# A change to a kernel

A Trainium2 kernel in raw Bass. Each change is traced through the code before it is run; then its result is given, and at the end why.

## The inputs

From the reference program:

~~~python
kernel_name = 'mk_conv_attn_hybrid_d4_conv_nchw256_r4_8990c9'
~~~

The reference program's inputs, by name, type and shape:

~~~text
x: float32 [32, 64, 16, 16]
L0_conv_dw0_w: float32 [64, 1, 3, 3]
L0_conv_dw0_s: float32 [64]
L0_conv_dw0_b: float32 [64]
L0_conv_f0_w1: float32 [128, 64, 1, 1]
L0_conv_f0_s1: float32 [128]
L0_conv_f0_b1: float32 [128]
L0_conv_f0_w2: float32 [64, 128, 1, 1]
L0_conv_f0_s2: float32 [64]
L0_conv_f0_b2: float32 [64]
L0_conv_wq: float32 [64, 64]
L0_conv_wkv: float32 [128, 64]
L0_conv_pos: float32 [1, 49, 64]
L0_conv_scale_p: float32 [1, 1, 64]
L0_conv_dwc_w: float32 [16, 1, 5, 5]
L0_conv_dwc_b: float32 [16]
L0_conv_proj_w: float32 [64, 64]
L0_conv_proj_b: float32 [64]
L0_conv_dw1_w: float32 [64, 1, 3, 3]
L0_conv_dw1_s: float32 [64]
L0_conv_dw1_b: float32 [64]
L0_conv_f1_w1: float32 [128, 64, 1, 1]
L0_conv_f1_s1: float32 [128]
L0_conv_f1_b1: float32 [128]
L0_conv_f1_w2: float32 [64, 128, 1, 1]
L0_conv_f1_s2: float32 [64]
L0_conv_f1_b2: float32 [64]
L1_conv_fc1_w: float32 [16, 64]
L1_conv_ln_g: float32 [16]
L1_conv_ln_b: float32 [16]
L1_conv_fc2_w: float32 [64, 16]
L1_conv_x_weight: float32 [1]
L2_attn_W_x: float32 [128, 64]
L2_attn_b_x: float32 [128]
L2_attn_W_slice: float32 [16, 16]
L2_attn_b_slice: float32 [16]
L2_attn_W_temp: float32 [1, 16]
L2_attn_b_temp: float32 [1]
L2_attn_W_out: float32 [64, 128]
L2_attn_b_out: float32 [64]
L2_ffn_U_i: float32 [64, 64]
L2_ffn_V_i: float32 [64, 64]
L2_ffn_b_i: float32 [64]
L2_ffn_U_f: float32 [64, 64]
L2_ffn_V_f: float32 [64, 64]
L2_ffn_b_f: float32 [64]
L2_ffn_U_c: float32 [64, 64]
L2_ffn_V_c: float32 [64, 64]
L2_ffn_b_c: float32 [64]
L2_ffn_U_o: float32 [64, 64]
L2_ffn_V_o: float32 [64, 64]
L2_ffn_b_o: float32 [64]
L3_attn_q_weight: float32 [64, 64]
L3_ffn_gate_w: float32 [64, 16]
L3_ffn_gate_b: float32 [16]
L3_ffn_w1: float32 [16, 64, 128]
L3_ffn_w2: float32 [16, 64, 128]
L3_ffn_w3: float32 [16, 128, 64]
~~~

## The kernel

This version passes the check below. Parts that the changes do not touch are left out, as marked.

~~~python
from contextlib import ExitStack
import numpy as np
import concourse.bass as bass
from concourse import mybir
ALU = mybir.AluOpType
ACT = mybir.ActivationFunctionType
AXX = mybir.AxisListType.X
F32 = mybir.dt.float32
F16 = mybir.dt.float16
BF16 = mybir.dt.bfloat16
P = 128
C = 64
B = 32
HB = B // 2
# ... lines 15 to 17 left out
TW = 512
# ... lines 19 to 30 left out
LAYOUT = {
    "conv0": dict(ident=128, dw0_w=9, dw0_s=1, dw0_b=1, f0_w1=256, f0_s1=1, f0_b1=1, f0_w2=256, f0_s2=1,
                  f0_b2=1),
    "attn": dict(wq=128, wk=128, wv=128, scale=128, pos=128, toep=16 * 128, dwc_b=1, proj=128, proj_b=1,
                 headmask=128, headind=8, slots=2),
    "rest": dict(dw1_w=9, dw1_s=1, dw1_b=1, f1_w1=256, f1_s1=1, f1_b1=1, f1_w2=256, f1_s2=1, f1_b2=1,
                 center=128, mean=128, pair=128, fold=128, group16=128, fc1=32, ln_g=32, ln_b=32, fc2=128,
                 x_weight=1, eps5=1, lstm_half=1, w_x=256, b_x=1, b_x_row=256, w_slice=128, b_slice=1, w_temp=128, b_temp=1,
# ... lines 39 to 62 left out
def conv_ffn_stage(nc, m, layer, out, stats=None):
# ... lines 64 to 67 left out
    with ExitStack() as c:
# ... lines 69 to 139 left out
        def _(act):
# ... lines 141 to 147 left out
            with act.Fori(0, TILES // 2) as i:
                for k in range(2):
# ... lines 150 to 152 left out
                    act.activation(y[:, k, :], m.bank[k][:], ACT.Identity, bias=dw_b[:, 0:1]).then_inc(y_ready, 1)
                for k in range(2):
                    t = 2 * i + k
                    for h in range(2):
                        act.wait_ge(up_done, 2 * t + h + 1)
                        act.activation(hid[:, k, h, :], m.bank[2 + 2 * k + h][:], ACT.Relu, bias=b1[:, 0:1],
                                       scale=s1[:, 0:1]).then_inc(hid_ready, 1)
                for k in range(2):
                    t = 2 * i + k
                    act.wait_ge(down_done, t + 1)
                    act.activation(branch[:, k, :], m.bank[6 + k][:], ACT.Identity, bias=b2[:, 0:1],
                                   scale=s2[:, 0:1]).then_inc(branch_ready, 1)
        @block.vector
        def _(dve):
# ... lines 167 to 175 left out
            for q in range(9):
                dve.tensor_scalar(diag[:, q, :], p["ident"], taps[:, q:q + 1], None, ALU.mult)\
# ... lines 178 to 195 left out
def attention_stage(nc, m, x2):
# ... lines 197 to 201 left out
    with ExitStack() as c:
# ... lines 203 to 208 left out
        bias = sb("bias", [P, 1])
# ... lines 210 to 222 left out
        names = ("ready0 act_ready0 zeroed ind xw_ready qkv_done base_ready sqa_ready cube_ready s2_ready "
                 "sqb_ready s6_ready root_ready inv_ready factor_ready kq_ready v_ready kv_done kvm_ready "
# ... lines 225 to 228 left out
        bank = m.bank
# ... lines 230 to 233 left out
        def _(pool):
            pool.sem_inc(s["out_ready"], 1)
            pool.memset(xw[:], 0.0).then_inc(s["zeroed"], 1)
            pool.memset(valz[:], 0.0).then_inc(s["zeroed"], 1)
            pool.wait_ge(s["zeroed"], 2)
# ... lines 239 to 257 left out
        def _(pe):
# ... lines 259 to 275 left out
            def kv_and_turn(i, n):
# ... lines 277 to 282 left out
                pe.transpose(bank[5][:, 0:P], kq[:, g % 2, 1, u * P:(u + 1) * P], p["ident"])\
# ... lines 284 to 294 left out
            pe.wait_ge(s["inv_ready"], 4)
# ... lines 296 to 299 left out
            with pe.Fori(0, TILES // 2) as i:
# ... lines 301 to 324 left out
                for j, (u0, nu) in enumerate(chunks):
                    for u in range(nu):
                        mm = pe.transpose(bank[yt_bank[j]][:, u * P:(u + 1) * P], ysum[:, u0 + u, :], p["ident"])
# ... lines 328 to 336 left out
        def _(act):
# ... lines 338 to 341 left out
            act.activation(sc[:, 0, :], p["scale"], ACT.Abs).then_inc(s["act_ready0"], 1)
            act.wait_ge(s["act_ready0"], 1)
            act.activation(sc[:, 1, :], sc[:, 0, :], ACT.Exp, scale=-1.0).then_inc(s["act_ready0"], 1)
            act.wait_ge(s["act_ready0"], 2)
            act.activation(sc[:, 2, :], sc[:, 1, :], ACT.Ln, bias=1.0).then_inc(s["act_ready0"], 1)
            act.activation(sc[:, 3, :], p["scale"], ACT.Relu).then_inc(s["act_ready0"], 1)
            act.wait_ge(s["ready0"], 1)
            act.activation(bias[:], bank[7][:, 0:1], ACT.Identity, bias=p["proj_b"][:, 0:1])\
               .then_inc(s["act_ready0"], 1)
            act.activation(sc[:, 0, 0:1], sc[:, 3, 0:1], ACT.Sqrt).then_inc(s["act_ready0"], 1)
# ... lines 352 to 372 left out
            def root(i, g):
                act.wait_ge(s["s2_ready"], 6 * i + g + 1)
                act.wait_ge(s["s6_ready"], 6 * i + g + 1)
                act.activation(roots[:], norms[:], ACT.Sqrt).then_inc(s["root_ready"], 1)
            act.wait_ge(s["ind"], U)
            with act.Fori(0, TILES // 2) as i:
# ... lines 379 to 398 left out
                for j, (u0, nu) in enumerate(chunks):
                    act.wait_ge(s["proj_done"], 5 * i + j + 1)
                    act.activation(proj[:, u0 * P:(u0 + nu) * P], bank[proj_bank[j]][:, 0:nu * P], ACT.Identity,
                                   bias=bias[:, 0:1]).then_inc(s["proj_ready"], 1)
        @block.vector
        def _(dve):
# ... lines 405 to 409 left out
            dve.tensor_tensor(inv_sc[:], sc[:, 2, :], sc[:, 3, :], ALU.add).then_inc(s["inv_ready"], 1)
            dve.wait_ge(s["inv_ready"], 1)
            dve.reciprocal(inv_sc[:], inv_sc[:]).then_inc(s["inv_ready"], 1)
            dve.wait_ge(s["inv_ready"], 2)
            dve.tensor_tensor(wq[:], p["wq"], inv_sc[:], ALU.mult)
            dve.tensor_tensor(wk[:], p["wk"], inv_sc[:], ALU.mult)
            dve.tensor_tensor(pos[:], p["pos"], inv_sc[:], ALU.mult).then_inc(s["inv_ready"], 1)
            dve.tensor_scalar(floor[:], inv_sc[:], 1e-6, None, ALU.mult).then_inc(s["inv_ready"], 1)
            dve.wait_ge(s["inv_ready"], 4)
# ... lines 419 to 422 left out
            def base_of(i, g):
# ... lines 424 to 427 left out
                dve.tensor_tensor(b[:, 0], kps, over3(pos[:]), ALU.add).then_inc(s["inv_ready"], 1)
                dve.scalar_tensor_tensor(b[:, 1], qps, 0.0, over3(floor[:]), ALU.max, ALU.add)
                dve.wait_ge(s["inv_ready"], 6 * i + g + 5)
# ... lines 431 to 440 left out
            def normalise(i, g):
                dve.wait_ge(s["root_ready"], 6 * i + g + 1)
                dve.reciprocal(factor[:, 0, :], roots[:, 1, :]).then_inc(s["factor_ready"], 1)
# ... lines 444 to 464 left out
            def divide(i, g):
# ... lines 466 to 469 left out
                dve.reciprocal(den[:, 1], den[:, 0]).then_inc(s["den_ready"], 1)
# ... lines 471 to 501 left out
def whiten_stage(nc, m):
    p = m.par
    with ExitStack() as c:
# ... lines 505 to 525 left out
        ga, bias = sb("ga", [P, HB]), sb("bias", [P, HB])
        mat = sb("mat", [P, 4, P])
        names = ("dve_step act_step st_ready pair_done var_ready std_ready sums_ready fold_done mu_ready xm_done "
                 "xv_ready fc1_done hvar_ready hstd_ready hrelu_ready turn_done ht_ready fc2_done sig_ready "
                 "centre_ready xc_ready xt_done xt_ready gram_done tile_gram mask_ready folded trace_in trace_done "
# ... lines 531 to 534 left out
        bank = m.bank
        @block.tensor
        def _(pe):
            pe.sem_inc(s["app_done"], 1)
            pe.sem_inc(s["tile_gram"], 1)
            pe.sem_inc(s["xt_done"], 1)
# ... lines 541 to 548 left out
            pe.transpose(bank[2][0:2 * HD, 0:HB], h[:, 7, :], p["ident"][0:HB, 0:HB]).then_inc(s["turn_done"], 1)
# ... lines 550 to 553 left out
            with pe.Fori(0, TILES // 2) as i:
                for k in range(2):
# ... lines 556 to 558 left out
                    for q in range(4):
                        mm = pe.transpose(bank[5 + k][:, q * P:(q + 1) * P], xc[:, k, q * P:(q + 1) * P], p["ident"])
                    mm.then_inc(s["xt_done"], 1)
# ... lines 562 to 592 left out
        def _(act):
            act.sem_inc(s["xc_ready"], 4)
            act.wait_ge(s["var_ready"], 1)
            act.activation(a[:], gvar[:], ACT.Sqrt).then_inc(s["std_ready"], 1)
            act.wait_ge(s["xm_done"], 1)
            act.activation(scal[:, 0:1], bank[3][:, 0:1], ACT.Sqrt).then_inc(s["scale_ready"], 1)
            act.wait_ge(s["hvar_ready"], 1)
            act.activation(hs[:, 2, :], hs[:, 1, :], ACT.Sqrt).then_inc(s["hstd_ready"], 1)
# ... lines 601 to 604 left out
            with act.Fori(0, TILES // 2) as i:
                for k in range(2):
                    t = 2 * i + k
                    act.wait_ge(s["xt_done"], 2 * i + 1)
                    for q in range(2):
                        n = 2 * t + q
                        act.activation(xc[:, k, q * HW:(q + 1) * HW], m.xa[:, bass.ds(n * HW, HW)], ACT.Identity,
                                       scale=a[:, bass.ds(n, 1)], bias=bc[:, bass.ds(n, 1)])\
                           .then_inc(s["xc_ready"], 1)
        @block.vector
        def _(dve):
# ... lines 616 to 637 left out
            dve.wait_ge(s["std_ready"], 1)
            link(dve.reciprocal(a[:], a[:]))
# ... lines 640 to 663 left out
            link(dve.reciprocal(hs[:, 3, :], hs[:, 2, :]))
# ... lines 665 to 670 left out
            with dve.Fori(0, TILES // 2) as i:
                for k in range(2):
                    t = 2 * i + k
                    dve.wait_ge(s["xt_done"], t + 2)
# ... lines 675 to 677 left out
            link(dve.reciprocal(scal[:, 3:4], scal[:, 0:1]))
# ... lines 679 to 692 left out
            link(dve.scalar_tensor_tensor(sigma[:], p["ident"], 1.0 / (B * HW), sigma[:], ALU.mult, ALU.add))
            link(dve.tensor_tensor(pw[:, 3, :], sigma[:], p["ident"], ALU.mult))
            dve.tensor_reduce(sums[:, 2:3], pw[:, 3, :], AXX, ALU.add).then_inc(s["trace_in"], 1)
            dve.wait_ge(s["trace_done"], 1)
            link(dve.reciprocal(scal[:, 6:7], bank[1][:, 0:1]))
            link(dve.tensor_scalar(sigma[:], sigma[:], scal[:, 6:7], None, ALU.mult))
            link(dve.tensor_scalar(pw[:, 3, :], sigma[:], 1.5, None, ALU.mult))
            dve.scalar_tensor_tensor(pw[:, 0, :], p["ident"], -0.5, pw[:, 3, :], ALU.mult, ALU.add)\
# ... lines 701 to 711 left out
            link(dve.tensor_tensor(bias[:], gate[:], b[:], ALU.mult))
            dve.wait_ge(s["wb_done"], 1)
            link(dve.tensor_tensor(bias[:], bias[:], bank[0][:, 0:HB], ALU.add))
            dve.sem_inc(s["b_ready"], 1)
            def matrix(n, k):
                dve.tensor_scalar(mat[:, k, :], wP[:], a[:, bass.ds(n, 1)], None, ALU.mult).then_inc(s["scaled"], 1)
                dve.wait_ge(s["scaled"], n + 1)
                dve.scalar_tensor_tensor(mat[:, k, :], p["ident"], ga[:, bass.ds(n, 1)], mat[:, k, :],
                                         ALU.mult, ALU.add).then_inc(s["mat_ready"], 1)
            dve.wait_ge(s["wp_ready"], 1)
            with dve.Fori(0, HB // 4) as i:
# ... lines 723 to 725 left out
                for k in range(4):
# ... lines 727 to 729 left out
                    dve.scalar_tensor_tensor(x, bank[k + 1][:, 0:HW], bias[:, bass.ds(n, 1)], x, ALU.add, ALU.add)\
                       .then_inc(s["out_ready"], 1)
def slice_attention_stage(nc, m):
    p = m.par
    LOG_NEG_LOG_EPS = float(np.log(-np.log(np.float32(1e-6)), dtype=np.float32))
    with ExitStack() as c:
        def sb(name, shape, dt=F32):
            return c.enter_context(nc.sbuf_tensor(f"sl_{name}", shape, dt))
        b_slice = sb("b_slice", [P, 1])
        sq, std, xn = sb("sq", [P, 2, TW]), sb("std", [P, 2, TW]), sb("xn", [P, 2, TW])
        xps = sb("xps", [P, 2, TW])
        clip, logit = sb("clip", [P, 2, TW]), sb("logit", [P, 2, TW])
        negmax = sb("negmax", [P, 2, 2])
        ex = sb("ex", [P, 2, 2, TW])
        tot, f = sb("tot", [P, 2, 4]), sb("f", [P, 4, 4])
# ... lines 745 to 752 stand in the diff
        block = c.enter_context(nc.Block())
        bank = m.bank
        XP, LG, TM = (4, 7), (2, 0), (3, 1)
        @block.tensor
        def _(pe):
            pe.sem_inc(s["xpt_done"], 1)
            pe.sem_inc(s["gt_done"], 1)
            pe.sem_inc(s["o_done"], 1)
            pe.sem_inc(s["lt_done"], 1)
            with pe.Fori(0, TILES // 2) as i:
                pe.wait_ge(s["out_ready"], 2 * i + 1)
                pe.wait_ge(s["logit_ready"], 4 * i + 1)
                for k in range(2):
                    pe.matmul(bank[k][:], p["center"], tile_of(m.xa, 2 * i + k), start=True, stop=True)\
                      .then_inc(s["centred"], 1)
                for k in range(2):
                    pe.wait_ge(s["sq_ready"], 2 * i + k + 1)
                    pe.matmul(bank[2 + k][:], p["mean"], sq[:, k, :], start=True, stop=True)\
                      .then_inc(s["var_done"], 1)
                for k in range(2):
                    t = 2 * i + k
                    pe.wait_ge(s["xn_ready"], 2 * i + 2)
                    for h in range(2):
                        pe.wait_ge(s["xps_ready"], 2 * t + 1)
                        pe.wait_ge(s["gtm_ready"], 2 * i + 1)
                        pe.wait_ge(s["bm_ready"], 2 * i + 1)
                        pe.matmul(bank[XP[h]][:], p["w_x"][:, h * P:(h + 1) * P], xn[:, k, :],
                                  start=True, stop=True).then_inc(s["xp_done"], 1)
                    pe.wait_ge(s["xpt_ready"], 2 * t + 1)
                    pe.wait_ge(s["et_ready"], 4 * i + 1)
                    for q in range(4):
                        mm = pe.matmul(bank[5 + q // 2][:, (q % 2) * 2 * P:(q % 2 + 1) * 2 * P],
                                       xn[:, k, q * P:(q + 1) * P], p["w_x"], start=True, stop=True)
                        if q % 2:
                            mm.then_inc(s["xpt_done"], 1)
                    for h in range(2):
                        pe.wait_ge(s["xps_ready"], 2 * t + h + 2)
                        pe.wait_ge(s["logit_ready"], 2 * t + 1)
                        pe.matmul(bank[TM[h]][:], p["w_temp"], xps[:, h, :], start=True, stop=True)
                        pe.matmul(bank[LG[h]][:], p["w_slice"], xps[:, h, :], start=True, stop=True)\
                          .then_inc(s["lt_done"], 1)
                for k in range(2):
                    t = 2 * i + k
                    pe.wait_ge(s["xpt_ready"], 4 * i + 5)
                    pe.wait_ge(s["et_ready"], 2 * t + 1)
                    for h in range(2):
                        pe.wait_ge(s["ex_ready"], 4 * t + 2 * h + 3)
                        for q in range(4):
                            mm = pe.transpose(bank[5 + h][:, q * P:(q + 1) * P], ex[:, k, h, q * P:(q + 1) * P],
                                              p["ident"])
                        mm.then_inc(s["et_done"], 1)
# ... lines 804 to 813 left out
                    pe.wait_ge(s["bm_ready"], t + 1)
                    for n in range(4):
                        mm = pe.matmul(bank[7][:, n * P:(n + 1) * P], gtm[:, n, :],
                                       p["w_out"][:, (n // 2) * P:(n // 2 + 1) * P], start=True, stop=True)
                    mm.then_inc(s["b_done"], 1)
                    pe.wait_ge(s["bm_ready"], t + 2)
                    pe.wait_ge(s["out_ready"], t + 1)
                    pe.wait_ge(s["logit_ready"], 4 * i + 5)
                    for b in range(2):
                        for h in range(2):
                            mm = pe.matmul(bank[2][:, b * HW:(b + 1) * HW], bm[:, 2 * h + b, :],
                                           ex[:, k, h, b * HW:(b + 1) * HW], start=(h == 0), stop=(h == 1))
                    mm.then_inc(s["o_done"], 1)
        @block.scalar
        def _(act):
# ... lines 829 to 835 stand in the diff
                    act.wait_ge(s["centred"], 2 * i + k + 1)
# ... lines 837 to 844 stand in the diff
                        act.wait_ge(s["xp_done"], 2 * t + h + 1)
# ... lines 846 to 851 stand in the diff
                        for b in range(2):
                            act.activation(ex[:, k, h, b * HW:(b + 1) * HW], logit[:, h, b * HW:(b + 1) * HW],
                                           ACT.Exp, bias=negmax[:, h, b:b + 1],
                                           accum_out=tot[:, k, 2 * h + b:2 * h + b + 1]).then_inc(s["ex_ready"], 1)
                for k in range(2):
                    t = 2 * i + k
                    for h in range(2):
                        act.wait_ge(s["et_done"], 2 * t + h + 1)
                        act.wait_ge(s["gt_done"], t + 1)
                        act.activation(et[:, h, :], bank[5 + h][:], ACT.Copy).then_inc(s["et_ready"], 1)
        @block.vector
        def _(dve):
            dve.sem_inc(s["xpt_ready"], 1)
            dve.sem_inc(s["bm_ready"], 1)
            dve.sem_inc(s["gtm_ready"], 1)
            dve.sem_inc(s["logit_ready"], 1)
            dve.sem_inc(s["out_ready"], 1)
            dve.tensor_scalar(b_slice[:], p["b_slice"], LOG_NEG_LOG_EPS, None, ALU.subtract).then_inc(s["bs_ready"], 1)
            dve.wait_ge(s["bs_ready"], 1)
            with dve.Fori(0, TILES // 2) as i:
# ... lines 872 to 879 stand in the diff
                    t = 2 * i + k
                    for j in range(2):
                        dve.wait_ge(s["xpt_done"], 2 * t + j + 2)
                        if k == 0:
                            dve.wait_ge(s["gt_done"], 2 * i + 1)
                        dve.tensor_tensor(xpt[:, k, 2 * j:2 * j + 2, :],
                                          bank[5 + j][:].rearrange("p (q n) -> p q n", q=2),
                                          p["b_x_row"].unsqueeze(1).broadcast_to([P, 2, 2 * P]), ALU.add)\
                           .then_inc(s["xpt_ready"], 1)
                    for h in range(2):
                        n = 2 * t + h
                        dve.wait_ge(s["lt_done"], n + 2)
                        dve.tensor_scalar(clip[:, h, :], bank[TM[h]][:], p["b_temp"][:, 0:1], 0.4, ALU.add, ALU.min)\
                           .then_inc(s["clip1"], 1)
# ... lines 894 to 902 stand in the diff
                        dve.wait_ge(s["logit_ready"], n + 2)
                        dve.tensor_reduce(negmax[:, h, :], logit[:, h, :].rearrange("p (b n) -> p b n", b=2),
                                          AXX, ALU.max).then_inc(s["max_ready"], 1)
                        dve.wait_ge(s["max_ready"], n + 1)
                        dve.tensor_scalar(negmax[:, h, :], negmax[:, h, :], -1.0, None, ALU.mult)\
                           .then_inc(s["negmax_ready"], 1)
                for k in range(2):
                    t = 2 * i + k
                    dve.wait_ge(s["ex_ready"], 4 * t + 5)
                    dve.reciprocal(f[:, 0, :], tot[:, k, :]).then_inc(s["f_step"], 1)
                    dve.wait_ge(s["f_step"], 5 * t + 1)
                    dve.tensor_tensor(f[:, 1, :], tot[:, k, :], f[:, 0, :], ALU.mult).then_inc(s["f_step"], 1)
                    dve.wait_ge(s["f_step"], 5 * t + 2)
                    dve.tensor_scalar(f[:, 1, :], f[:, 1, :], 1e-5, None, ALU.add).then_inc(s["f_step"], 1)
                    dve.wait_ge(s["f_step"], 5 * t + 3)
                    dve.reciprocal(f[:, 2, :], f[:, 1, :]).then_inc(s["f_step"], 1)
# ... lines 919 to 935 left out
def lstm_stage(nc, m):
    p = m.par
    STEPS = 8
    CH = STEPS * HB
    SC = 2.0 ** 12
    with ExitStack() as c:
        def sb(name, shape, dt=F32):
            return c.enter_context(nc.sbuf_tensor(f"ls_{name}", shape, dt))
        xn = sb("xn", [P, COLS + CH])
        hs = sb("hs", [P, COLS])
        sq, std = sb("sq", [P, 4, TW]), sb("std", [P, 4, TW])
        u = sb("u", [P, 3, P])
        bias = sb("bias", [P, P])
        vs, rest = sb("vs", [P, 3, P]), sb("rest", [P, 3, P])
        vp = [sb(f"v{k}", [P, 3, P], BF16) for k in range(3)]
        gates, ig, cell, hc, tc = (sb("gates", [P, 3, HB]), sb("ig", [P, HB]), sb("cell", [P, HB]),
# ... lines 952 to 958 stand in the diff
        s = {n: sem(n) for n in names}
        block = c.enter_context(nc.Block())
        bank = m.bank
        xn_bt = xn[:, 0:COLS].rearrange("p (t b) -> p b t", b=HB)
        hs_bt = hs[:].rearrange("p (t b) -> p b t", b=HB)
        xa_bt = m.xa[:].rearrange("p (b t) -> p b t", b=HB)
        @block.tensor
        def _(pe):
            pe.sem_inc(s["var_done"], 1)
            with pe.Fori(0, TILES // 4) as i:
                for k in range(4):
                    pe.wait_ge(s["xn_ready"], 4 * i + 1)
                    pe.matmul(bank[k][:], p["center"], tile_of(m.xa, 4 * i + k), start=True, stop=True)\
                      .then_inc(s["centred"], 1)
                for k in range(4):
                    pe.wait_ge(s["sq_ready"], 4 * i + k + 1)
                    pe.matmul(bank[4 + k][:], p["mean"], sq[:, k, :], start=True, stop=True)\
                      .then_inc(s["var_done"], 1)
            def prepare(chunk, b, part):
                if part == 0:
                    pe.matmul(bank[b][:, 0:3 * CH], bias[0:3, :], p["gate_sel"][0:3, :], start=True, stop=False,
# ... lines 980 to 984 left out
            pe.wait_ge(s["xn_ready"], TILES + 1)
            pe.wait_ge(s["u_ready"], 1)
            pe.wait_ge(s["zeros"], 1)
            for part in range(4):
                prepare(0, 0, part)
            with pe.Fori(0, HW // (2 * STEPS)) as i:
                for b in range(2):
                    for q in range(STEPS):
                        t = 2 * STEPS * i + STEPS * b + q
                        pe.wait_ge(s["h1_ready"], t + 1)
                        for part in range(3):
                            for g in range(3):
                                o = bank[b][:, (3 * q + g) * HB:(3 * q + g + 1) * HB]
                                pe.matmul(o, vp[part][:, g, :], h1[:], start=False, stop=False,
                                          skip_group_check=True)
                        pe.wait_ge(s["h2_ready"], t + 1)
                        for part in range(2):
                            for g in range(3):
                                o = bank[b][:, (3 * q + g) * HB:(3 * q + g + 1) * HB]
                                mm = pe.matmul(o, vp[part][:, g, :], h2[:], start=False, stop=(part == 1),
                                               skip_group_check=True)
                        mm.then_inc(s["z_done"], 1)
                        if q < 4:
# ... lines 1008 to 1014 stand in the diff
                    act.wait_ge(s["centred"], 4 * i + k + 1)
                    act.wait_ge(s["var_done"], 4 * i + 1)
                    act.activation(sq[:, k, :], bank[k][:], ACT.Square).then_inc(s["sq_ready"], 1)
# ... lines 1018 to 1025 stand in the diff
                for b in range(2):
                    for q in range(STEPS):
                        t = 2 * STEPS * i + STEPS * b + q
                        act.wait_ge(s["z_done"], t + 1)
                        act.activation(gates[:], bank[b][:, 3 * q * HB:3 * (q + 1) * HB].rearrange(
                            "p (g b) -> p g b", g=3), ACT.Tanh).then_inc(s["gates_ready"], 1)
                        act.wait_ge(s["cell_ready"], t + 1)
                        act.activation(tc[:], cell[:], ACT.Tanh).then_inc(s["tc_ready"], 1)
        @block.vector
        def _(dve):
            dve.sem_inc(s["xn_ready"], 1)
            count = [0]
            def link(ins):
                count[0] += 1
                ins.then_inc(s["w_step"], 1)
                dve.wait_ge(s["w_step"], count[0])
# ... lines 1042 to 1045 left out
            link(dve.tensor_scalar(bias[0:3, :], p["lstm_b"][0:3, :], p["lstm_half"][0:3, :], None, ALU.mult))
            link(dve.tensor_copy(vp[0][:], vs[:]))
            link(dve.tensor_tensor(rest[:], vs[:], vp[0][:], ALU.subtract))
            link(dve.tensor_copy(vp[1][:], rest[:]))
            link(dve.tensor_tensor(vs[:], rest[:], vp[1][:], ALU.subtract))
            dve.tensor_copy(vp[2][:], vs[:])
            dve.memset(xn[:, COLS:COLS + CH], 0.0)
            dve.memset(hc[:], 0.0)
            dve.memset(h1[:], 0.0)
            link(dve.memset(h2[:], 0.0))
            dve.sem_inc(s["u_ready"], 1)
            dve.sem_inc(s["zeros"], 1)
            dve.sem_inc(s["h1_ready"], 1)
            dve.sem_inc(s["h2_ready"], 1)
            dve.sem_inc(s["hc_ready"], 1)
            with dve.Fori(0, TILES // 4) as i:
# ... lines 1062 to 1069 stand in the diff
            with dve.Fori(0, HW // (2 * STEPS)) as i:
                for b in range(2):
                    for q in range(STEPS):
                        t = 2 * STEPS * i + STEPS * b + q
                        dve.wait_ge(s["gates_ready"], t + 1)
                        dve.scalar_tensor_tensor(ig[:], gates[:, 0, :], 1.0, gates[:, 1, :], ALU.add, ALU.mult)\
                           .then_inc(s["ig_ready"], 1)
                        dve.wait_ge(s["ig_ready"], t + 1)
                        dve.wait_ge(s["hc_ready"], t + 1)
                        dve.scalar_tensor_tensor(cell[:], ig[:], 0.5, hc[:], ALU.mult, ALU.add)\
                           .then_inc(s["cell_ready"], 1)
                        dve.tensor_scalar(og[:], gates[:, 2, :], SC / 2, SC / 2, ALU.mult, ALU.add)\
                           .then_inc(s["og_ready"], 1)
                        dve.wait_ge(s["og_ready"], t + 1)
                        dve.wait_ge(s["tc_ready"], t + 1)
# ... lines 1085 to 1087 left out
                        dve.wait_ge(s["h32_ready"], t + 1)
                        dve.tensor_tensor(h2[:], h32, h1[:], ALU.subtract).then_inc(s["h2_ready"], 1)
                        dve.scalar_tensor_tensor(hc[:], h32, 1.0 / SC, cell[:], ALU.mult, ALU.mult)\
                           .then_inc(s["hc_ready"], 1)
                    t0 = 2 * STEPS * i + STEPS * b
                    x = xa_bt[:, :, bass.ds(t0, STEPS)]
                    dve.scalar_tensor_tensor(x, hs_bt[:, :, bass.ds(t0, STEPS)], 1.0 / SC, x, ALU.mult, ALU.add)\
                       .then_inc(s["out_ready"], 1)
def sigmoid_attention_stage(nc, m):
    p = m.par
    with ExitStack() as c:
        def sb(name, shape, dt=F32):
            return c.enter_context(nc.sbuf_tensor(f"sg_{name}", shape, dt))
        sem = c.enter_context(StageSemaphores(nc, "sg"))
        sq, std, xn = sb("sq", [P, 2, TW]), sb("std", [P, 2, TW]), sb("xn", [P, 2, TW])
# ... lines 1103 to 1109 stand in the diff
        bank = m.bank
        SB = (6, 7, 3)
        @block.tensor
        def _(pe):
            pe.sem_inc(s["v_done"], 1)
            pe.sem_inc(s["s_done"], 1)
            with pe.Fori(0, TILES // 2) as i:
                pe.wait_ge(s["out_ready"], 2 * i + 1)
                pe.wait_ge(s["att_ready"], 8 * i + 1)
                for k in range(2):
                    pe.matmul(bank[k][:], p["center"], tile_of(m.xa, 2 * i + k), start=True, stop=True)\
                      .then_inc(s["centred"], 1)
                for k in range(2):
                    pe.wait_ge(s["sq_ready"], 2 * i + k + 1)
                    pe.matmul(bank[2 + k][:], p["mean"], sq[:, k, :], start=True, stop=True)\
                      .then_inc(s["var_done"], 1)
                for k in range(2):
                    t = 2 * i + k
                    pe.wait_ge(s["xn_ready"], 2 * i + 2)
                    pe.wait_ge(s["q_ready"], 2 * t + 1)
                    pe.matmul(bank[4][:], p["q_w"], xn[:, k, :], start=True, stop=True).then_inc(s["q_done"], 1)
                    pe.wait_ge(s["xt_ready"], t + 1)
                    for q in range(4):
                        mm = pe.transpose(bank[5][:, q * P:(q + 1) * P], xn[:, k, q * P:(q + 1) * P], p["ident"])
                    mm.then_inc(s["xt_done"], 1)
                    pe.wait_ge(s["q_ready"], 2 * t + 3)
# ... lines 1136 to 1146 left out
                        h, b = n // 2, n % 2
                        pe.wait_ge(s["att_ready"], 4 * t + n + 2)
                        for q in range(2):
                            mm = pe.matmul(bank[k][C * h:C * (h + 1), b * HW:(b + 1) * HW],
                                           xt[:, (2 * b + q) * P + C * h:(2 * b + q) * P + C * (h + 1)],
                                           att[:, n % 3, q * HW:(q + 1) * HW], start=(q == 0), stop=(q == 1))
                        mm.then_inc(s["v_done"], 1)
                    scores(0)
                    scores(1)
                    for n in range(4):
                        values(n)
                        if n < 2:
                            scores(n + 2)
        @block.scalar
# ... lines 1161 to 1167 stand in the diff
                for k in range(2):
                    act.wait_ge(s["centred"], 2 * i + k + 1)
# ... lines 1170 to 1177 stand in the diff
                    act.wait_ge(s["s_done"], 4 * t + 1)
                    for h in range(2):
                        r = slice(C * h, C * (h + 1))
                        act.activation(qz[r, h, :], bank[4][r, :], ACT.Copy).then_inc(s["q_ready"], 1)
                    for n in range(4):
                        act.wait_ge(s["s_done"], 4 * t + n + 2)
                        act.wait_ge(s["v_done"], 4 * t + (0 if n < 3 else n - 2) + 1)
                        act.activation(att[:, n % 3, :], bank[SB[n % 3]][:], ACT.Sigmoid).then_inc(s["att_ready"], 1)
        @block.vector
        def _(dve):
            dve.sem_inc(s["xt_ready"], 1)
            dve.sem_inc(s["out_ready"], 1)
            dve.memset(qz[:], 0.0).then_inc(s["zeroed"], 1)
            with dve.Fori(0, TILES // 2) as i:
# ... lines 1192 to 1199 stand in the diff
                    dve.wait_ge(s["xt_done"], t + 1)
                    dve.wait_ge(s["v_done"], 4 * t + 1)
                    dve.tensor_copy(xt[:], bank[5][:]).then_inc(s["xt_ready"], 1)
                    dve.wait_ge(s["v_done"], 4 * t + 5)
                    x = tile_of(m.xa, t)
                    dve.tensor_tensor(x, bank[k][:], x, ALU.add).then_inc(s["out_ready"], 1)
def route_stage(nc, m):
    p = m.par
    G = TILES * 4 * 2
    with ExitStack() as c:
        def sb(name, shape, dt=F32):
            return c.enter_context(nc.sbuf_tensor(f"ro_{name}", shape, dt))
        sem = c.enter_context(StageSemaphores(nc, "ro"))
        sq, std, xn = sb("sq", [P, 2, TW]), sb("std", [P, 2, TW]), sb("xn", [P, 2, TW])
        x1 = sb("x1", [P, 2, TW], F16)
        lg = sb("lg", [P, G, E])
        e, e2, pick = sb("e", [P, G, E]), sb("e2", [P, G, E]), sb("pick", [P, G, E])
        masks = sb("masks", [P, 2, G, E])
# ... lines 1218 to 1224 stand in the diff
        bank = m.bank
        @block.tensor
        def _(pe):
            pe.sem_inc(s["gate_done"], 1)
            with pe.Fori(0, TILES // 2) as i:
                for k in range(2):
                    pe.wait_ge(s["xn_ready"], 2 * i + 1)
                    pe.matmul(bank[k][:], p["center"], tile_of(m.xa, 2 * i + k), start=True, stop=True)\
                      .then_inc(s["centred"], 1)
                for k in range(2):
                    pe.wait_ge(s["sq_ready"], 2 * i + k + 1)
                    pe.matmul(bank[2 + k][:], p["mean"], sq[:, k, :], start=True, stop=True)\
                      .then_inc(s["var_done"], 1)
                for k in range(2):
                    pe.wait_ge(s["xn_ready"], 2 * i + k + 2)
                    pe.wait_ge(s["lg_ready"], 2 * i + 1)
                    for q in range(4):
                        mm = pe.matmul(bank[4 + k][:, q * 2 * E:(q + 1) * 2 * E], xn[:, k, q * P:(q + 1) * P],
                                       p["gate_w"], start=True, stop=True)
                    mm.then_inc(s["gate_done"], 1)
            pe.wait_ge(s["d_ready"], 1)
            for t in range(TILES):
                if t >= 2:
                    pe.wait_ge(s["dt_ready"], t - 1)
                for q in range(4):
                    g = 2 * (4 * t + q)
                    mm = pe.transpose(bank[6 + t % 2][0:2 * E, q * P:(q + 1) * P],
                                      e2[:, g:g + 2, :].rearrange("p g e -> p (g e)"), p["ident"])
# ... lines 1253 to 1259 stand in the diff
                    act.wait_ge(s["centred"], 2 * i + k + 1)
# ... lines 1261 to 1268 stand in the diff
                act.wait_ge(s["dt_done"], t + 1)
                if t >= 2:
                    act.wait_ge(s["stored"], 16 * (t - 1))
                act.activation(dt[:, t % 2, :], bank[6 + t % 2][0:2 * E, :], ACT.Copy).then_inc(s["dt_ready"], 1)
        @block.sync
        def _(sp):
            for t in range(TILES):
                sp.wait_ge(s["dt_ready"], t + 1)
                if t:
                    sp.wait_ge(s["stored"], 16 * t)
                sp.dma_start(m.route[:, :, t, :].rearrange("h e n -> (h e) n"), dt[:, t % 2, :])\
                  .then_inc(s["stored"], 16)
            sp.wait_ge(s["stored"], 16 * TILES)
        @block.gpsimd
        def _(pool):
            pool.wait_ge(m.moe_landed, 32)
            n = 0
            def link(ins):
                nonlocal n
                n += 1
                ins.then_inc(s["w_step"], 1)
                pool.wait_ge(s["w_step"], n)
            link(pool.tensor_scalar(wb[:, 0, :], m.w12[:], 1.0 / XSCALE, None, ALU.mult))
            link(pool.tensor_copy(m.wp[0][:], wb[:, 0, :]))
            link(pool.tensor_tensor(wb[:, 1, :], wb[:, 0, :], m.wp[0][:], ALU.subtract))
            link(pool.tensor_copy(m.wp[1][:], wb[:, 1, :]))
            link(pool.tensor_tensor(wb[:, 0, :], wb[:, 1, :], m.wp[1][:], ALU.subtract))
            pool.tensor_copy(m.wp[2][:], wb[:, 0, :]).then_inc(s["w_step"], 1)
# ... lines 1297 to 1310 stand in the diff
                    dve.wait_ge(s["xn_ready"], t + 2)
                    dve.tensor_scalar(x1[:, k, :], xn[:, k, :], XSCALE, None, ALU.mult).then_inc(s["x1_ready"], 1)
                    dve.wait_ge(s["x1_ready"], t + 1)
                    for h in range(2):
                        r = slice(C * h, C * (h + 1))
                        o = m.xs[h][:, bass.ds(t * TW, TW)]
                        dve.tensor_copy(o[0:C, :], x1[r, k, :])
                        dve.scalar_tensor_tensor(o[C:P, :], xn[r, k, :], XSCALE, x1[r, k, :],
                                                 ALU.mult, ALU.subtract).then_inc(s["parts_ready"], 1)
                for k in range(2):
                    t = 2 * i + k
                    dve.wait_ge(s["gate_done"], t + 2)
                    dve.tensor_tensor(lg[:, bass.ds(t * 8, 8), :].rearrange("p (q h) e -> p q (h e)", h=2),
                                      bank[4 + k][:, 0:8 * E].rearrange("p (q n) -> p q n", q=4),
                                      p["gate_b"].unsqueeze(1).broadcast_to([P, 4, 2 * E]), ALU.add)\
# ... lines 1326 to 1350 left out
            link(dve.reciprocal(top[:, 0, :], top[:, 3, :]))
            dve.tensor_tensor(e2[:], e2[:], over(top[:, 0, :]), ALU.mult).then_inc(s["d_ready"], 1)
def expert_stage(nc, m):
    p = m.par
    with ExitStack() as c:
# ... lines 1356 to 1361 left out
        s = {n: sem(n) for n in ("warm", "up1_done", "up2_done", "gated_ready", "hid_ready", "down_done",
# ... lines 1363 to 1366 left out
        bank = m.bank
# ... lines 1368 to 1418 left out
        def _(act):
            act.sem_inc(s["gated_ready"], 2)
            act.activation(gated[:, 0, 0:1], p["ident"][:, 0:1], ACT.Silu).then_inc(s["warm"], 1)
            act.wait_ge(s["warm"], 1)
# ... lines 1423 to 1470 left out
def build(nc, x, dram, out):
    m = Mem()
    m.x, m.dram, m.out = x, dram, out
    with ExitStack() as c:
# ... lines 1475 to 1479 left out
        m.bank = [c.enter_context(nc.psum_tensor(f"bank{k}", [P, TW], F32)) for k in range(8)]
# ... lines 1481 to 1485 left out
        m.eps5 = m.par["eps5"]
# ... lines 1487 to 1499 left out
def both(w, cols=None):
    o = np.zeros((2 * w.shape[0], 2 * w.shape[1]), w.dtype)
# ... lines 1502 to 1508 left out
def by_half(w):
    o = np.zeros((P, 2 * w.shape[1]), w.dtype)
# ... lines 1511 to 1513 left out
def out_by_half(w):
    o = np.zeros((w.shape[0], 2 * P), w.dtype)
# ... lines 1516 to 1518 left out
def padded_rows(a, n=P):
    o = np.zeros((n, a.shape[1]), a.dtype)
    o[:a.shape[0]] = a
    return o
def lay_out(v):
# ... lines 1524 to 1538 left out
    q["scale"] = rows(np.tile(v["L0_conv_scale_p"].reshape(C), 2))
    pos = np.zeros((P, P), f)
# ... lines 1541 to 1544 left out
    toep = np.zeros((P, HD, P), f)
# ... lines 1546 to 1559 left out
    q["ident"] = np.eye(P, dtype=f)
# ... lines 1561 to 1584 left out
    lstm_b = np.zeros((3, P), f)
# ... lines 1586 to 1591 left out
    q["eps5"] = np.full((P, 1), 1e-5, f)
# ... lines 1593 to 1606 left out
def heads8(w):
    o = np.zeros((P, P), w.dtype)
# ... lines 1609 to 1624 left out
~~~

## The check

Each version is built for the chip and then run in the instruction-level simulator with its race detector on. The run must end, and the outputs must be finite and agree with the reference within bounds. A version can fail by a data race, a semaphore race, a deadlock, NaN or inf, wrong values, a read of memory that it has not written, or a refusal by the build. The simulator fills memory that was never written with NaN and refuses most reads of bytes that still belong to an earlier tile.

## Change 1, to the kernel above

~~~diff
--- before.py
+++ after.py
@@ -745,8 +745,8 @@
         xpt = sb("xpt", [P, 2, 4, 2 * P])
         et = sb("et", [P, 2, TW])
         gtm, bm = sb("gtm", [P, 4, P]), sb("bm", [P, 4, P])
-        names = ("bs_ready centred sq_ready var_done std_ready inv_ready xn_ready xp_done xps_ready lt_done "
-                 "clip1 clip2 clip3 logit_ready max_ready negmax_ready ex_ready xpt_done xpt_ready et_done "
+        names = ("bs_ready centred sq_ready var_done std_ready ln_ready xn_ready xp_done xps_ready lt_done "
+                 "clip1 clip2 ln_temp inv_temp logit_ready max_ready negmax_ready ex_ready xpt_done xpt_ready et_done "
                  "et_ready gt_done gtm_ready b_done f_step bm_ready o_done out_ready warm").split()
         sem = c.enter_context(StageSemaphores(nc, "sl"))
         s = {n: sem(n) for n in names}
@@ -829,7 +829,7 @@
             act.sem_inc(s["ex_ready"], 1)
             act.sem_inc(s["et_ready"], 1)
             act.sem_inc(s["xps_ready"], 1)
-            act.activation(std[:, 0, 0:1], p["ident"][:, 0:1], ACT.Sqrt).then_inc(s["warm"], 1)
+            act.activation(std[:, 0, 0:1], p["ident"][:, 0:1], ACT.Exp).then_inc(s["warm"], 1)
             act.wait_ge(s["warm"], 1)
             with act.Fori(0, TILES // 2) as i:
                 for k in range(2):
@@ -837,8 +837,11 @@
                     act.activation(sq[:, k, :], bank[k][:], ACT.Square).then_inc(s["sq_ready"], 1)
                 for k in range(2):
                     act.wait_ge(s["var_done"], 2 * i + k + 1)
-                    act.activation(std[:, k, :], bank[2 + k][:], ACT.Sqrt, bias=m.eps5[:, 0:1])\
-                       .then_inc(s["std_ready"], 1)
+                    act.activation(std[:, k, :], bank[2 + k][:], ACT.Ln, bias=m.eps5[:, 0:1])\
+                       .then_inc(s["ln_ready"], 1)
+                for k in range(2):
+                    act.wait_ge(s["ln_ready"], 2 * i + k + 1)
+                    act.activation(std[:, k, :], std[:, k, :], ACT.Exp, scale=-0.5).then_inc(s["std_ready"], 1)
                 for k in range(2):
                     t = 2 * i + k
                     for h in range(2):
@@ -846,6 +849,12 @@
                         act.wait_ge(s["lt_done"], 2 * t + 1)
                         act.activation(xps[:, h, :], bank[XP[h]][:], ACT.Identity, bias=p["b_x"][:, 0:1])\
                            .then_inc(s["xps_ready"], 1)
+                    for h in range(2):
+                        n = 2 * t + h
+                        act.wait_ge(s["clip2"], n + 1)
+                        act.activation(clip[:, h, :], clip[:, h, :], ACT.Ln).then_inc(s["ln_temp"], 1)
+                        act.wait_ge(s["ln_temp"], n + 1)
+                        act.activation(clip[:, h, :], clip[:, h, :], ACT.Exp, scale=-1.0).then_inc(s["inv_temp"], 1)
                     for h in range(2):
                         act.wait_ge(s["negmax_ready"], 2 * t + h + 1)
                         act.wait_ge(s["o_done"], 2 * i + 1)
@@ -872,8 +881,6 @@
                 for k in range(2):
                     t = 2 * i + k
                     dve.wait_ge(s["std_ready"], t + 1)
-                    dve.reciprocal(std[:, k, :], std[:, k, :]).then_inc(s["inv_ready"], 1)
-                    dve.wait_ge(s["inv_ready"], t + 1)
                     dve.wait_ge(s["xpt_done"], 4 * i + 1)
                     dve.tensor_tensor(xn[:, k, :], bank[k][:], std[:, k, :], ALU.mult).then_inc(s["xn_ready"], 1)
                 for k in range(2):
@@ -894,9 +901,9 @@
                         dve.wait_ge(s["clip1"], n + 1)
                         dve.tensor_scalar(clip[:, h, :], clip[:, h, :], -0.4, 0.5, ALU.max, ALU.add)\
                            .then_inc(s["clip2"], 1)
-                        dve.wait_ge(s["clip2"], n + 1)
-                        dve.reciprocal(clip[:, h, :], clip[:, h, :]).then_inc(s["clip3"], 1)
-                        dve.wait_ge(s["clip3"], n + 1)
+                    for h in range(2):
+                        n = 2 * t + h
+                        dve.wait_ge(s["inv_temp"], n + 1)
                         dve.wait_ge(s["ex_ready"], 4 * t + 1)
                         dve.scalar_tensor_tensor(logit[:, h, :], bank[LG[h]][:], b_slice[:, 0:1], clip[:, h, :],
                                                  ALU.add, ALU.mult).then_inc(s["logit_ready"], 1)
@@ -952,7 +959,7 @@
                                    sb("hc", [P, HB]), sb("tc", [P, HB]))
         og = sb("og", [P, HB])
         h1, h2 = sb("h1", [P, HB], F16), sb("h2", [P, HB], F16)
-        names = ("w_step u_ready centred sq_ready var_done std_ready inv_ready xn_ready zeros warm z_done "
+        names = ("w_step u_ready centred sq_ready var_done std_ready ln_ready xn_ready zeros warm z_done "
                  "gates_ready ig_ready cell_ready tc_ready og_ready h1_ready h32_ready h2_ready hc_ready "
                  "out_ready").split()
         sem = c.enter_context(StageSemaphores(nc, "ls"))
@@ -1008,7 +1015,7 @@
                             prepare(2 * i + b + 1, 1 - b, q)
         @block.scalar
         def _(act):
-            act.activation(std[:, 0, 0:1], p["ident"][:, 0:1], ACT.Sqrt).then_inc(s["warm"], 1)
+            act.activation(std[:, 0, 0:1], p["ident"][:, 0:1], ACT.Exp).then_inc(s["warm"], 1)
             act.wait_ge(s["warm"], 1)
             with act.Fori(0, TILES // 4) as i:
                 for k in range(4):
@@ -1018,8 +1025,11 @@
                 for k in range(4):
                     act.wait_ge(s["var_done"], 4 * i + k + 2)
                     act.wait_ge(s["xn_ready"], 4 * i + 1)
-                    act.activation(std[:, k, :], bank[4 + k][:], ACT.Sqrt, bias=m.eps5[:, 0:1])\
-                       .then_inc(s["std_ready"], 1)
+                    act.activation(std[:, k, :], bank[4 + k][:], ACT.Ln, bias=m.eps5[:, 0:1])\
+                       .then_inc(s["ln_ready"], 1)
+                for k in range(4):
+                    act.wait_ge(s["ln_ready"], 4 * i + k + 1)
+                    act.activation(std[:, k, :], std[:, k, :], ACT.Exp, scale=-0.5).then_inc(s["std_ready"], 1)
             act.wait_ge(s["xn_ready"], TILES + 1)
             act.activation(std[:, 0, 0:1], p["ident"][:, 0:1], ACT.Tanh).then_inc(s["warm"], 1)
             with act.Fori(0, HW // (2 * STEPS)) as i:
@@ -1062,8 +1072,6 @@
                 for k in range(4):
                     t = 4 * i + k
                     dve.wait_ge(s["std_ready"], t + 1)
-                    dve.reciprocal(std[:, k, :], std[:, k, :]).then_inc(s["inv_ready"], 1)
-                    dve.wait_ge(s["inv_ready"], t + 1)
                     dve.tensor_tensor(xn_bt[:, bass.ds(2 * t, 2), :], bank[k][:].rearrange("p (b t) -> p b t", b=2),
                                       std[:, k, :].rearrange("p (b t) -> p b t", b=2), ALU.mult)\
                        .then_inc(s["xn_ready"], 1)
@@ -1103,7 +1111,7 @@
         qz = sb("qz", [P, 2, TW])
         xt = sb("xt", [P, TW])
         att = sb("att", [P, 3, TW])
-        names = ("zeroed warm centred sq_ready var_done std_ready inv_ready xn_ready q_done q_ready xt_done "
+        names = ("zeroed warm centred sq_ready var_done std_ready ln_ready xn_ready q_done q_ready xt_done "
                  "xt_ready s_done att_ready v_done out_ready").split()
         s = {n: sem(n) for n in names}
         block = c.enter_context(nc.Block())
@@ -1161,7 +1169,7 @@
         def _(act):
             act.sem_inc(s["q_ready"], 1)
             act.sem_inc(s["att_ready"], 1)
-            act.activation(std[:, 0, 0:1], p["ident"][:, 0:1], ACT.Sqrt).then_inc(s["warm"], 1)
+            act.activation(std[:, 0, 0:1], p["ident"][:, 0:1], ACT.Exp).then_inc(s["warm"], 1)
             act.wait_ge(s["warm"], 1)
             act.wait_ge(s["zeroed"], 1)
             with act.Fori(0, TILES // 2) as i:
@@ -1170,8 +1178,11 @@
                     act.activation(sq[:, k, :], bank[k][:], ACT.Square).then_inc(s["sq_ready"], 1)
                 for k in range(2):
                     act.wait_ge(s["var_done"], 2 * i + k + 1)
-                    act.activation(std[:, k, :], bank[2 + k][:], ACT.Sqrt, bias=m.eps5[:, 0:1])\
-                       .then_inc(s["std_ready"], 1)
+                    act.activation(std[:, k, :], bank[2 + k][:], ACT.Ln, bias=m.eps5[:, 0:1])\
+                       .then_inc(s["ln_ready"], 1)
+                for k in range(2):
+                    act.wait_ge(s["ln_ready"], 2 * i + k + 1)
+                    act.activation(std[:, k, :], std[:, k, :], ACT.Exp, scale=-0.5).then_inc(s["std_ready"], 1)
                 for k in range(2):
                     t = 2 * i + k
                     act.wait_ge(s["q_done"], t + 1)
@@ -1192,8 +1203,6 @@
                 for k in range(2):
                     t = 2 * i + k
                     dve.wait_ge(s["std_ready"], t + 1)
-                    dve.reciprocal(std[:, k, :], std[:, k, :]).then_inc(s["inv_ready"], 1)
-                    dve.wait_ge(s["inv_ready"], t + 1)
                     dve.tensor_tensor(xn[:, k, :], bank[k][:], std[:, k, :], ALU.mult).then_inc(s["xn_ready"], 1)
                 for k in range(2):
                     t = 2 * i + k
@@ -1218,7 +1227,7 @@
         top = sb("top", [P, 4, G])
         wb = sb("wb", [P, 2, 2 * E * HID])
         dt = sb("dt", [2 * E, 2, TW])
-        names = ("warm centred sq_ready var_done std_ready inv_ready xn_ready x1_ready parts_ready gate_done "
+        names = ("warm centred sq_ready var_done std_ready ln_ready xn_ready x1_ready parts_ready gate_done "
                  "lg_ready exp_in e_ready step w_step d_ready dt_done dt_ready stored").split()
         s = {n: sem(n) for n in names}
         block = c.enter_context(nc.Block())
@@ -1253,7 +1262,7 @@
                 mm.then_inc(s["dt_done"], 1)
         @block.scalar
         def _(act):
-            act.activation(std[:, 0, 0:1], p["ident"][:, 0:1], ACT.Sqrt).then_inc(s["warm"], 1)
+            act.activation(std[:, 0, 0:1], p["ident"][:, 0:1], ACT.Exp).then_inc(s["warm"], 1)
             act.wait_ge(s["warm"], 1)
             with act.Fori(0, TILES // 2) as i:
                 for k in range(2):
@@ -1261,8 +1270,11 @@
                     act.activation(sq[:, k, :], bank[k][:], ACT.Square).then_inc(s["sq_ready"], 1)
                 for k in range(2):
                     act.wait_ge(s["var_done"], 2 * i + k + 1)
-                    act.activation(std[:, k, :], bank[2 + k][:], ACT.Sqrt, bias=m.eps5[:, 0:1])\
-                       .then_inc(s["std_ready"], 1)
+                    act.activation(std[:, k, :], bank[2 + k][:], ACT.Ln, bias=m.eps5[:, 0:1])\
+                       .then_inc(s["ln_ready"], 1)
+                for k in range(2):
+                    act.wait_ge(s["ln_ready"], 2 * i + k + 1)
+                    act.activation(std[:, k, :], std[:, k, :], ACT.Exp, scale=-0.5).then_inc(s["std_ready"], 1)
             act.wait_ge(s["exp_in"], 1)
             act.activation(e[:], lg[:], ACT.Exp).then_inc(s["e_ready"], 1)
             for t in range(TILES):
@@ -1297,14 +1309,14 @@
         @block.vector
         def _(dve):
             dve.sem_inc(s["lg_ready"], 1)
+            dve.sem_inc(s["parts_ready"], 1)
             dve.sem_inc(s["xn_ready"], 1)
             with dve.Fori(0, TILES // 2) as i:
                 for k in range(2):
                     t = 2 * i + k
                     dve.wait_ge(s["std_ready"], t + 1)
-                    dve.reciprocal(std[:, k, :], std[:, k, :]).then_inc(s["inv_ready"], 1)
-                    dve.wait_ge(s["inv_ready"], t + 1)
                     dve.wait_ge(s["gate_done"], 2 * i + 1)
+                    dve.wait_ge(s["parts_ready"], 4 * i + 1)
                     dve.tensor_tensor(xn[:, k, :], bank[k][:], std[:, k, :], ALU.mult).then_inc(s["xn_ready"], 1)
                 for k in range(2):
                     t = 2 * i + k
~~~

### Trace

1. The hunks, in order.
- Slice stage names: `inv_ready` becomes `ln_ready`; `clip3` becomes `ln_temp`, `inv_temp`.
- Slice ACT: warm-up Sqrt becomes Exp; Sqrt of `bank[2 + k]` becomes Ln into `std[:, k, :]` (`ln_ready`), then in-place Exp with scale -0.5 (`std_ready`).
- Slice ACT: new in-place Ln and Exp on `clip[:, h, :]`, on `clip2`, `ln_temp`, `inv_temp`.
- Slice DVE: the reciprocal of `std` and its wait go; the `clip` reciprocal goes; the h loop splits in two, the second half waits on `inv_temp`.
- LSTM: the same `std` edits, four tiles a trip, banks 4 to 7.
- Sigmoid and route stages: the same `std` edits, two tiles a trip.
- Route DVE: a first increment of `parts_ready`, and a wait for 4i+1 before the write of `xn`.

2. Values and operands. exp(-0.5·ln(var+1e-5)) equals 1/sqrt(var+1e-5); var is a mean of squares, so Ln gets a positive argument. `clip` is min(x, 0.4), then max with -0.4, plus 0.5: it lies in [0.1, 0.9] and exp(-ln(clip)) is its reciprocal. Exp of `ident` entries 0 or 1 is finite. ScalarE reading fp32 PSUM and fp32 SBUF is legal. Slice has one semaphore more. The Ln writes all of `std[:, k, :]` before Exp reads it, under `ln_ready`.

3. Slice, `std`. `ln_ready` counts 1, 2 in trip 0, 2i+1, 2i+2 in trip i, matching the waits. Can Ln of trip i overwrite `std` under DVE's multiply of trip i-1? Ln waits on `var_done` 2i+k+1, from a PE matmul behind `pe.wait_ge(s["out_ready"], 2 * i + 1)` and, a trip earlier, `xn_ready` 2i. That value (1, 2 after trip 0) means both multiplies completed. Closed.

4. Slice, the removed `inv_ready` wait and `xn`. Readers of `xn[:, k, :]` are PE matmuls only; `dve.wait_ge(s["xpt_done"], 4 * i + 1)` stays. With the preset 1 and two increments a tile, trip 0 ends at 5, which is 4·1+1.

5. Slice, `clip` across engines. DVE write (`clip2` n+1), ACT Ln (`ln_temp` n+1), ACT Exp (`inv_temp` n+1), DVE logit. For t=0: n=0, 1, counts 1, 2; t=3: counts 7, 8. Can the next tile's `clip1` write overtake the logit that reads `clip[:, h, :]`? After each logit stands `dve.wait_ge(s["logit_ready"], n + 2)`, passed before tile t+1 begins, and that logit itself waited on `inv_temp`, so ACT's accesses are covered too.

6. Slice, a cycle? For tile t, ACT: two `xps` copies, then waits `clip2`. DVE needs `lt_done` n+2, PE needs `xps_ready` 2t+h+2 (given before the new wait) and `logit_ready` 2t+1 (previous tile). DVE's logit needs `inv_temp` n+1 and `ex_ready` 4t+1, the previous tile's. ACT produces both `inv_temp` before waiting on `negmax_ready`; DVE produces both `clip2` in its first loop. No wait points backwards. Banks: DVE reads 3, 1, then 2, 0; PE rewrites them after `logit_ready` 2t+1. ACT's Ln of bank 2+k precedes, since PE's lt matmuls follow `xn_ready` 2i+2.

7. LSTM. `var_done` starts at 1, so Ln waits 4i+k+2, plus `xn_ready` 4i+1: with the preset, trip 0 ends at 5, which covers all four earlier reads of `std`. DVE's multiplies write disjoint columns of `xn`. The later Tanh warm-up into `std` waits for TILES+1. DVE's read of `bank[k]` follows ACT's Square through `sq_ready`, `var_done`, `ln_ready`, `std_ready`. Nothing opens.

8. Sigmoid, `std` and `xn`. Removed with the reciprocal: only the wait on `inv_ready`. Readers of `xn` are PE instructions. In trip i, `std_ready` chains back to the centring matmul, behind `out_ready` 2i+1; that DVE add waited on `v_done` 4t+5, the last matmul of the previous trip. The Trainium skill, PSUM — Partial Sum Buffer, states that matmuls complete in program order, so the earlier reads are done. `std` reuse: the multiply of trip i-1 is covered by PE's `xn_ready` wait of that same trip, for 2i, only if the count has no preset; no preset is printed in the sigmoid DVE block, so it reaches 2 after trip 0, as waited.

9. Route, `xn`. DVE itself reads `xn[r, k, :]` in the `parts_ready` instructions, two a tile, four a trip. With the new preset the count is 5 after trip 0, 9 after trip 1; the waits are 1, 5, 9. They match, and the wait replaces what the reciprocal gave. Other waiters on `parts_ready` are not printed.

10. Route, `x1`. `x1[:, k, :]` is rewritten in trip i after the `parts_ready` wait. Its other reader, `dve.tensor_copy(o[0:C, :], x1[r, k, :])`, has no increment, but each is followed by the incrementing instruction; the passing kernel's ordering of it also rested on a later DVE completion, and the new wait is of that kind and later than the copy. The Trainium skill gives DVE a strict FIFO queue; step closes on `parts_ready` 4i+1.

11. Route, `std` and banks. PE centring waits `xn_ready` 2i+1: preset 1, so 3 after trip 0, both multiplies done; Ln chains from it through `var_done`. Banks 2+k are rewritten after `sq_ready`, behind the same wait, and `xn_ready` implies the Ln completed. `sq` is rewritten after `centred`, which follows the earlier variance matmuls.

12. The route softmax Exp on `e` and LSTM Tanh change only table loads; the Trainium skill, ScalarE: Activation LUTs, says the compiler places a load before each activation that needs one. It also warns exp is off by up to 165 ULP, about 2e-5 relative; the route stage picks experts from logits, so a near tie could flip. The bounds are not printed.

13. Weighing. No certain fault appeared: counts agree in all four stages and the new ACT and DVE exchange has no cycle. Possible only: a flipped route or drift giving wrong values, and an unprinted wait on `parts_ready`. The riskiest new access is the route write of `xn[:, k, :]` over DVE's own earlier reads, closed by `dve.wait_ge(s["parts_ready"], 4 * i + 1)`; next the slice rewrite of `clip`, closed by the `logit_ready` n+2 wait. The version should pass.

Verdict before the run: it passes the check (chance of passing: 82 in 100).

### Result

The version passed the check.

## Why change 1 passed

A near version failed with a data race:

~~~text
RaceCondition: Single-core race (core 0)
WRITE(ro_xn) without proper synchronization with prior op READ(ro_xn) which is DVE instruction #2717, but this WRITE is only synchronized with DVE instructions through #2715.
Prior Instruction I-4750 : DVE TensorScalarPtr out=[dt.float16@xs0_set:R[DVE_tmp_4748][[4096, 64], [1, 512]]] in=[dt.float32@ro_xn_set+512:[[1024, 64], [1, 512]], 1024, dt.float16@ro_x1_set+512:[[1024, 64], [1, 512]]] op0=AluOpType.mult reverse0=False op1=AluOpType.subtract reverse1=False apply_transpose=False is_tensor_scalar_addr=False is_scalar_tensor_tensor=True is_tensor_tensor_scan=False negate_second_output=False  update:S[ro_parts_ready]++1
[cut]
~~~

From that version to this one:

~~~diff
--- before.py
+++ after.py
@@ -1310,4 +1310,5 @@
         def _(dve):
             dve.sem_inc(s["lg_ready"], 1)
+            dve.sem_inc(s["parts_ready"], 1)
             dve.sem_inc(s["xn_ready"], 1)
             with dve.Fori(0, TILES // 2) as i:
@@ -1316,4 +1317,5 @@
                     dve.wait_ge(s["std_ready"], t + 1)
                     dve.wait_ge(s["gate_done"], 2 * i + 1)
+                    dve.wait_ge(s["parts_ready"], 4 * i + 1)
                     dve.tensor_tensor(xn[:, k, :], bank[k][:], std[:, k, :], ALU.mult).then_inc(s["xn_ready"], 1)
                 for k in range(2):
~~~

The weak place is the route stage's write `dve.tensor_tensor(xn[:, k, :], bank[k][:], std[:, k, :], ALU.mult)`, because DVE itself read `xn` a trip earlier. The deciding rule comes from the message: a DVE write counts as ordered only after DVE instructions up to the last one whose completion a wait or an explicit drain has shown. In the passing kernel the reciprocal and its `inv_ready` wait gave that order; the change removes both.

The near version had no substitute. I-4750 is the `scalar_tensor_tensor` that increments `parts_ready`; offset 512 and `xs0` make it k=1, h=0. The writer is cut from the message; it is likely the next trip's multiply into `xn[:, 1, :]`. #2715, two before #2717, is likely the k=1 `tensor_scalar` into `x1`, waited on through `x1_ready`. That wait covers the k=0 reads but not the k=1 reads after it. `gate_done` 2i+1 covers PE's reads only.

`dve.wait_ge(s["parts_ready"], 4 * i + 1)` closes it. With the added preset and four increments a trip, the count is 1, 5, 9 before trips 0, 1, 2, so the four reads that increment it have completed; the trip's two `tensor_scalar` reads of `xn` were already waited on through `x1_ready`.

The Trainium skill, VectorE: DVE Perf Modes, measures same-engine read-after-write as unsafe and does not say the same of write-after-read; harm on a chip is not run.

The trace in hindsight. The forecast was right. Step 9 decided it: the counts 1, 5, 9 hold, and it saw that the wait replaces the reciprocal's ordering. Steps 4 and 8 named PE as the only reader of `xn` although parts of both stages are left out; in the sigmoid stage those parts lie only in the PE block, but in the slice stage the end of the DVE block is among them. Step 10 closed the unsignalled `tensor_copy` on queue order; the message's "through #2715" shows that the checker counts this way, which settles nothing for the chip. The pass settles, for the simulator, both doubts of step 13: no unprinted wait on `parts_ready` broke, and values stayed within bounds. The exp error of step 12 on a chip is not run.

To carry over. When a change removes a DVE instruction together with the wait on its completion, list each buffer that DVE both reads and later rewrites, and find the wait that now orders the last read before the rewrite. Recount that wait with its preset and its increments per trip.
